# A change to a kernel

A Trainium2 kernel in raw Bass for eight cores. Each change is traced through the code before it is run; then its result is given, and at the end why.

## The inputs

From the reference program:

~~~python
kernel_name = 'mk_sandwich_d1_jaxref_2048_308333'
def setup_inputs(seed: int = 0):
    np.random.seed(seed)
    _w = jnp.asarray
    def _L0_attn_setup():
        import jax, jax.numpy as jnp
        import numpy as np
        B, S, DM = (2, 2048, 2048)
        H, KVH, HD = (16, 4, 128)
        REP = H // KVH
        ROPE_BASE = 10000.0
        EPS = 1e-06
        def _rope_tables(seq_len, dim):
            inv_freq = 1.0 / ROPE_BASE ** (jnp.arange(0, dim, 2, dtype=jnp.float32) / dim)
            t = jnp.arange(seq_len, dtype=jnp.float32)
            freqs = jnp.outer(t, inv_freq)
            emb = jnp.concatenate([freqs, freqs], -1)
            return (jnp.cos(emb), jnp.sin(emb))
        def _rotate_half(x):
            d = x.shape[-1] // 2
            return jnp.concatenate([-x[..., d:], x[..., :d]], axis=-1)
        key = jax.random.key(seed)
        k0, k1, k2, k3, k4 = jax.random.split(key, 5)
        w = lambda k, o, i: jax.random.normal(k, (o, i), jnp.float32) * (1.0 / np.sqrt(i))
        return {'x': jax.random.normal(k0, (B, S, DM), jnp.float32), 'Wq': w(k1, H * HD, DM), 'Wk': w(k2, KVH * HD, DM), 'Wv': w(k3, KVH * HD, DM), 'Wo': w(k4, DM, H * HD)}
    _L0_attn_in = _L0_attn_setup()
    def _L0_ffn_setup():
        import jax, jax.numpy as jnp
        import numpy as np
        EPS = 1e-08
        def _quantize(w):
            gamma = jnp.mean(jnp.abs(w))
            return jnp.clip(jnp.round(w / (gamma + EPS)), -1.0, 1.0)
        def _bitlinear(x, w):
            return jnp.matmul(x, _quantize(w).T)
        key = jax.random.key(seed)
        k1, k2, k3, k4 = jax.random.split(key, 4)
        d, h = (2048, 5632)
        x = jax.random.normal(k1, (4, 2048, d), dtype=jnp.float32)
        w1 = jax.random.normal(k2, (h, d), dtype=jnp.float32)
        w2 = jax.random.normal(k3, (h, d), dtype=jnp.float32)
        w3 = jax.random.normal(k4, (d, h), dtype=jnp.float32)
        return {'x': x, 'w1': w1, 'w2': w2, 'w3': w3}
    _L0_ffn_in = _L0_ffn_setup()
    _d = {
        "L0_attn_x": _L0_attn_in["x"],
        "L0_attn_Wq": _L0_attn_in["Wq"],
        "L0_attn_Wk": _L0_attn_in["Wk"],
        "L0_attn_Wv": _L0_attn_in["Wv"],
        "L0_attn_Wo": _L0_attn_in["Wo"],
        "L0_ffn_w1": _L0_ffn_in["w1"],
        "L0_ffn_w2": _L0_ffn_in["w2"],
        "L0_ffn_w3": _L0_ffn_in["w3"],
    }
    _x0 = _d["L0_attn_x"]
    _d["L0_attn_x"] = jax.random.normal(jax.random.fold_in(jax.random.key(seed), 1), (8, 2048, 2048), dtype=_x0.dtype)
    del _x0
    return _d
~~~

## The kernel

This version passes the check below. Parts that the changes do not touch are left out, as marked.

~~~python
import numpy as np
import ml_dtypes
from contextlib import ExitStack
import concourse.bass as bass
import concourse.mybir as mybir
from concourse.bass_utils import run_bass_kernel_spmd
from concourse.alu_op_type import AluOpType as OP
F32 = mybir.dt.float32
BF16 = mybir.dt.bfloat16
FP8 = mybir.dt.float8e4
AF = mybir.ActivationFunctionType
AXL = mybir.AxisListType
BF = ml_dtypes.bfloat16
S, D, HD = 2048, 2048, 128
NT = 16
HFF = 5632
NHC = HFF // 128
NW = HFF * D
# ... lines 19 to 26 stand in the diff
KF = 131072
VT = 147456
RING = 163840
WB = 180224
CS = 188416
# ... lines 32 to 41 stand in the diff
OD = 40960
class Pieces:
    def __init__(self):
        self.rows = []
        self.at = {}
# ... lines 47 to 53 stand in the diff
            self.at.setdefault(place, []).append(n)
            tot[eng] += 1
            self.cnt.append(dict(tot))
            if kind != "gam":
                self.cast[(kind, idx)] = tot[eng]
        def gamma(place, engs):
            for e in engs:
                k = next(gam, None)
                if k is not None:
                    put(place, e, "gam", k)
# ... lines 64 to 69 left out
        for r in range(NU):
# ... lines 71 to 73 left out
            elif 29 <= r < 33:
                strip = 4 + r - 29
            elif 45 <= r < 49:
                strip = 8 + r - 45
            elif 56 <= r < 60:
                strip = 12 + r - 56
            if strip is not None:
                put(("u", r), "A", "wq", 2 * strip)
                put(("u", r), "A", "wq", 2 * strip + 1)
            elif r >= 68:
# ... lines 84 to 95 stand in the diff
PC = Pieces()
NPC = len(PC.rows)
NRA, NRD = PC.cnt[-1]["A"], PC.cnt[-1]["D"]
def q_unit(r):
    if r < 16:
        return r % 4, r // 4
# ... lines 102 to 140 stand in the diff
            self.prev.append(last[sl])
            last[sl] = n
        self.n = {row: n for n, row in enumerate(self.rows)}
        self.signs, c = {}, 0
        for row in self.rows:
            if row[0] in "qw":
                c += 1
                self.signs[row] = c
SC = Strips()
def build_nc():
    nc = bass.Bass("TRN2", target_bir_lowering=False)
    def ext(name, shape, dt=F32):
        return nc.dram_tensor(name, shape, dt, kind="ExternalInput").ap()
# ... lines 154 to 157 left out
    w1s = ext("w1s", [NHC, 128, 2048])
    w2s = ext("w2s", [NHC, 128, 2048])
    w3s = ext("w3s", [NHC, 128, 2048])
    cosd = ext("cosd", [128, S], BF16)
    sind = ext("sind", [128, S], BF16)
# ... lines 163 to 168 stand in the diff
        psa = ctx.enter_context(nc.psum_tensor("psa", [128, 2048], F32))
        psb = ctx.enter_context(nc.psum_tensor("psb", [128, 2048], F32))
        arena = big[:]
        def sem(name):
            return ctx.enter_context(nc.semaphore(name))
        def f32(off, cols):
            return arena[:, off // 4:off // 4 + cols]
        def b16(off, cols):
            return arena[:, off // 4:off // 4 + cols // 2].bitcast(BF16)
        def f8(off, cols):
            return arena[:, off // 4:off // 4 + cols // 4].bitcast(FP8)
        def bank(k, c0=0, n=512):
            t = psa if k < 4 else psb
            return t[:, 512 * (k % 4) + c0:512 * (k % 4) + c0 + n]
        def bank16(k):
            return bank(k).bitcast(BF16)
        def after(eng, s, n):
            if n > 0:
                eng.wait_ge(s, n)
        q_all = b16(Q0, 16 * S).rearrange("p (h t) -> p h t", t=S)
# ... lines 189 to 198 left out
        qb = [b16(TMP + 3072 + 1024 * n, 512) for n in range(2)]
# ... lines 200 to 206 left out
        gcol = f32(FIX + 1024, 220)
        onesf = f32(FIX + 1904, 128)
# ... lines 209 to 216 left out
        gsum = col[:, 16:19]
        thr = col[:, 20:26]
# ... lines 219 to 229 stand in the diff
                b16(HID1, NHC * 256).rearrange("p (h t) -> p h t", t=256)]
        x1d = [f32(X1D + 8192 * n, 2048) for n in range(2)]
        od = [f32(OD + 8192 * n, 2048) for n in range(2)]
        def strip(g, h):
            if g == 3:
                return b16([WB, WB + 4096, KF, KF + 4096][h], 2048)
            return b16(49152 + 4096 * h, 2048)
        def unit_strip(r):
            return strip(None if r < 16 else (r - 16) // 16, r % 4)
        def qchunk(g, i):
            return q_all[:, 4 * g:4 * g + 4, 128 * i:128 * i + 128]
# ... lines 241 to 246 left out
        r_act, r_dve = sem("ring_act"), sem("ring_dve")
        setup = sem("setup")
        a_bn, a_stat, a_ln, a_rstd = sem("a_bn"), sem("a_stat"), sem("a_ln"), sem("a_rstd")
        a_xn, a_tr, a_xnt = sem("a_xn"), sem("a_tr"), sem("a_xnt")
        a_pv, a_v = sem("a_pv"), sem("a_v")
        a_p, a_qb, a_cs, a_rot = sem("a_p"), sem("a_qb"), sem("a_cs"), sem("a_rot")
        a_exp, a_min, a_fin = sem("a_exp"), sem("a_min"), sem("a_fin")
        t_s, t_m, t_nd, t_ln, t_x = sem("t_s"), sem("t_m"), sem("t_nd"), sem("t_ln"), sem("t_x")
        t_o, t_sc, t_st = sem("t_o"), sem("t_sc"), sem("t_st")
        t_kt, t_ke = sem("t_kt"), sem("t_ke")
        xr_ld = [sem(f"xr_ld{n}") for n in range(2)]
        x1_st = [sem(f"x1_st{n}") for n in range(2)]
        b_u, b_cp, b_bn, b_st1, b_ln1 = sem("b_u"), sem("b_cp"), sem("b_bn"), sem("b_st1"), sem("b_ln1")
        b_r1, b_nm, b_xb, b_x1 = sem("b_r1"), sem("b_nm"), sem("b_xb"), sem("b_x1")
# ... lines 261 to 269 stand in the diff
        x1_ld = [sem(f"x1_ld{n}") for n in range(2)]
# ... lines 271 to 280 stand in the diff
            return 4 if t == NT - 1 else 1
        ND = [sum(parts(t) for t in range(k)) for k in range(NT + 1)]
        block = ctx.enter_context(nc.Block())
        @block.sync
        def _(sp):
            def load_piece(n):
                _, kind, k = PC.rows[n]
                if kind == "wv":
                    src = wv[k]
                elif kind == "wk":
                    src = wqk[k // 2, k % 2]
                elif kind == "wq":
                    src = wqk[4 + k // 2, k % 2]
                elif kind == "wo":
                    src = wo[k // 2, k % 2]
                else:
                    w = w1s if k < 88 else w2s
                    src = w[(k % 88) // 2, :, 1024 * (k % 2):1024 * (k % 2) + 1024]
# ... lines 299 to 307 left out
            sp.dma_start(out=cst_t, in_=cst).then_inc(c_ld, 16)
            load_pieces(("x", 0))
            sp.wait_ge(a_xn, 9)
            sp.dma_start(out=cos_t, in_=cosd).then_inc(cs_ld, 16)
            sp.dma_start(out=sin_t, in_=sind).then_inc(cs_ld, 16)
            for i in range(1, NT):
# ... lines 314 to 316 left out
            for n in range(4):
                load_pieces(("t", n))
# ... lines 319 to 327 stand in the diff
                if p is None:
# ... lines 329 to 351 stand in the diff
                sp.dma_start(out=x1d[t % 2], in_=x1s[128 * t:128 * t + 128, :]).then_inc(x1_ld[t % 2], 16)
# ... lines 353 to 359 stand in the diff
            load_x1(0)
            sp.dma_start(out=hbuf[1], in_=hids[1]).then_inc(h_ld[1], 16)
            load_x1(1)
            for t in range(2, NT):
                if t % 2 == 0 and t + 2 < NT:
                    sp.wait_ge(d_u, 4 * t)
                    sp.dma_start(out=hbuf[(t // 2 + 1) % 2], in_=hids[t // 2 + 1]).then_inc(
                        h_ld[(t // 2 + 1) % 2], 16)
                load_x1(t)
            sp.wait_ge(y_st[0], 16 * 8)
            sp.wait_ge(y_st[1], 16 * (7 + 4))
        @block.gpsimd
        def _(pool):
            for i in range(NT):
                if 1 <= i < 4:
                    pool.wait_ge(r_act, (2, 4, 6)[i - 1])
                after(pool, a_xn, i - 3)
# ... lines 377 to 380 left out
            for i in range(NT):
                pool.wait_ge(b_x1, i + 1)
                pool.dma_start(out=x1s[128 * i:128 * i + 128, :], in_=ob[i % 2]).then_inc(x1_st[i % 2], 16)
# ... lines 384 to 393 stand in the diff
                    pool.wait_ge(d_y, ND[t] + k + 1)
                    pool.dma_start(out=y[128 * t:128 * t + 128, n * k:n * k + n],
                                   in_=od[t % 2][:, n * k:n * k + n]).then_inc(y_st[t % 2], 16)
        @block.tensor
        def _(pe):
            def transposes(src, banks, s, first_wait):
                for half in range(2):
                    first_wait(half)
                    for k in range(8):
                        d = 8 * half + k
                        mm = pe.transpose(bank16(banks[half])[:, 128 * k:128 * k + 128],
# ... lines 405 to 510 left out
            for n in range(7):
# ... lines 512 to 527 left out
                for oc in oc_at[n]:
                    pe.wait_ge(r_act, PC.cast[("wo", 2 * oc + 1)])
                    for b in ([0, 3], [0, 1, 3])[n] if n < 2 else range(4):
                        mm = wo_mm(0, oc, b, b)
# ... lines 532 to 541 left out
            for i in range(1, NT):
# ... lines 543 to 545 left out
                for b in range(4):
                    u = 4 * i + b
                    after(pe, b_cp, u - 5)
                    for oc in range(16):
                        mm = wo_mm(i, oc, b, u)
                    mm.then_inc(b_u, 1)
# ... lines 552 to 610 stand in the diff
                                mm.then_inc(d_u, 1)
                    continue
# ... lines 613 to 615 left out
                if t == 1:
                    pe.wait_ge(c_hid, 4 * NHC)
                for b in range(4):
                    after(pe, d_cp, 4 * (t - 2) + b + 1)
                    for hc in range(NHC):
                        mm = ffn2_mm(t, b, hc)
                    mm.then_inc(d_u, 1)
        @block.scalar
        def _(act):
            def use_pieces(place, lo=0, hi=9):
                for n in PC.of(place, "A")[lo:hi]:
                    _, kind, k = PC.rows[n]
                    act.wait_ge(r_ld[n % 4], 16 * (n // 4 + 1))
                    src = ring[n % 4]
# ... lines 630 to 632 left out
                    if kind == "wv":
                        dst = wvb[:, 1024 * k:1024 * k + 1024]
                    elif kind == "wk":
                        dst = strip(None, k // 2)[:, 1024 * (k % 2):1024 * (k % 2) + 1024]
# ... lines 637 to 722 left out
            def evict2(i):
                for half in range(2):
                    act.wait_ge(b_tr, 2 * i + half + 1)
                    act.copy(q_all[:, 8 * half:8 * half + 8, 128 * i:128 * i + 128],
                             hv(bank16(((5, 6) if i < 15 else (3, 7))[half]))).then_inc(b_xnt, 1)
            def signs(row):
                kind, k = row
                n = SC.n[row]
                c = SC.signs[row]
# ... lines 732 to 751 stand in the diff
                act.activation(sb, src, AF.Sign, bias=thr[:, 2 * w + 1:2 * w + 2]).then_inc(c_sgn, 1)
            for b in range(4):
                copy_o(0, b)
            use_pieces(("b", 0))
            for i in range(1, NT + 1):
# ... lines 757 to 760 left out
                if i < NT:
                    copy_o(i, 0)
                    copy_o(i, 1)
                rstd_x1(i - 1)
                if i < NT:
# ... lines 766 to 807 stand in the diff
                act.activation(lnv[0], mv[0][:, 1:2], AF.Ln, bias=eps_ln4).then_inc(d_ln, 1)
                act.wait_ge(d_ln, t + 1)
# ... lines 810 to 827 left out
        def _(dve):
# ... lines 829 to 930 left out
            def threshold(w, bk, n):
                dve.wait_ge(g_mm, n)
                dve.tensor_scalar(thr[:, 2 * w:2 * w + 1], bank(bk, 0, 1), 0.5 / NW, 0.5 * EPS_Q,
                                  OP.mult, OP.add)
                dve.tensor_scalar(thr[:, 2 * w + 1:2 * w + 2], bank(bk, 0, 1), -0.5 / NW, -0.5 * EPS_Q,
                                  OP.mult, OP.add).then_inc(g_thr, 1)
            def norm2(i):
                dve.wait_ge(b_r2, i + 1)
                if i >= 2:
                    dve.wait_ge(b_tr, 2 * (i - 1))
                else:
                    dve.wait_ge(a_p, NU)
                dve.tensor_scalar(xnb[i % 2], ob[i % 2], mv2[:, 0:1], rstd2,
                                  OP.subtract, OP.mult).then_inc(b_xn, 1)
            for b in range(3):
# ... lines 946 to 952 stand in the diff
                neg_mean(i - 1)
                x1_tile(i - 1)
# ... lines 955 to 1018 stand in the diff
            def finish(t):
# ... lines 1020 to 1022 left out
                dve.tensor_scalar(nmr, mv[0][:, 0:1], rstd[0], -1.0, OP.mult, OP.mult).then_inc(d_nm, 1)
                n = D // parts(t)
                for k in range(parts(t)):
                    dve.wait_ge(d_xb, ND[t] + k + 1)
                    dve.scalar_tensor_tensor(od[t % 2][:, n * k:n * k + n], od[t % 2][:, n * k:n * k + n],
                                             rstd[0], x1d[t % 2][:, n * k:n * k + n],
                                             OP.mult, OP.add).then_inc(d_y, 1)
# ... lines 1030 to 1073 left out
~~~

## The check

Each version is built for the chip and then run in the instruction-level simulator with its race detector on. The run must end, and the outputs must be finite and agree with the reference within bounds. A version can fail by a data race, a semaphore race, a deadlock, NaN or inf, wrong values, a read of memory that it has not written, or a refusal by the build. The simulator fills memory that was never written with NaN and refuses most reads of bytes that still belong to an earlier tile.

## Change 1, to the kernel above

~~~diff
--- before.py
+++ after.py
@@ -19,8 +19,7 @@
 EPS_LN, EPS_ATT, EPS_Q = 1e-5, 1e-6, 1e-8
 NU = 80
 LAG = 22
-NA = 11
-NW2A = 28
+NPAIR = 44
 ARENA_F32 = 52984
 Q0 = 0
 XN = 65536
@@ -32,10 +31,17 @@
 TMP = 196608
 FIX = 208896
 W3Q = 65536
-HIDO = 155648
-QS = 188416
-SB = 200704
-SIG = 204800
+TX = 65536
+GATE = 114688
+PU = KF + 6144
+WS1 = KF
+QS1 = VT
+HIDO = VT + 8192
+QS0 = 188416
+WS0 = 196608
+EARLY = 196608
+W3T = 202752
+SB = 204800
 HID0 = 163840
 HID1 = 0
 X1D = 24576
@@ -47,7 +53,7 @@
         self.cnt = []
         self.cast = {}
         tot = {"A": 0, "D": 0}
-        gam = iter(range(88 + 2 * NW2A))
+        gam = iter(range(176))
         def put(place, eng, kind, idx):
             n = len(self.rows)
             self.rows.append((eng, kind, idx))
@@ -84,12 +90,12 @@
                 put(("u", r), "A", "wo", 2 * (r - 68))
                 put(("u", r), "A", "wo", 2 * (r - 68) + 1)
             else:
-                gamma(("u", r), "AD")
+                gamma(("u", r), "ADA" if r >= 33 and r % 2 else "AD")
         for n in range(4):
             put(("t", n), "A", "wo", 24 + 2 * n)
             put(("t", n), "A", "wo", 25 + 2 * n)
         for i in range(NT):
-            gamma(("b", i), "ADAD" if i < 2 else "ADA")
+            gamma(("b", i), "ADAD")
         assert next(gam, None) is None
     def of(self, place, eng):
         return [n for n in self.at.get(place, []) if self.rows[n][0] == eng]
@@ -102,39 +108,49 @@
     return 4 + 4 * ((r - 16) // 16) + r % 4, (r // 4) % 4
 def upd_count(j):
     return 15 * (j // 16) + min(j % 16 + 1, 15)
-SEQ = ([2 * h for h in range(NA)] + [2 * h + 1 for h in range(NA)] + list(range(2 * NA, 2 * NHC)))
-POS = {s: p for p, s in enumerate(SEQ)}
-UNITS = [(0, 0), (0, 1), (0, 2), (2, 0), (2, 1), (2, 2), (0, 3), (2, 3)]
-for _s in SEQ[2:]:
-    UNITS += [(_s, _t) for _t in range(4)]
-UIDX = {u: n for n, u in enumerate(UNITS)}
-GATES = [(s // 2, t) for s, t in UNITS if s % 2 == 0]
-GIDX = {g: n for n, g in enumerate(GATES)}
-def unit_bank(s, tb):
-    return 4 * ((s // 2 if s // 2 < NA else s) % 2) + tb
-PREV_USER = {}
-_last = {}
-for _u in UNITS:
-    PREV_USER[_u] = _last.get(unit_bank(*_u))
-    _last[unit_bank(*_u)] = _u
-NG2 = NHC - NW2A
-G2_AT = {p: [NW2A + 2 * p, NW2A + 2 * p + 1] for p in range(NG2 // 2)}
-G3_AT = {p: [k for k in range(3 * (p - 8) // 2, 3 * (p - 7) // 2) if k < NHC] for p in range(8, 40)}
-P_G2, P_G3 = 9, 40
-Q3_AT = {p: [p - 42] for p in range(42, 42 + NHC)}
+PLAIN = [(0, 0), (0, 1), (0, 2), (1, 0), (1, 1), (1, 2), (0, 3), (1, 3)]
+ORDER = [(1, 0), (6, 0), (5, 0), (1, 1), (6, 1), (5, 1), (7, 0), (2, 0), (4, 0), (7, 1), (3, 0),
+         (2, 1), (4, 1), (3, 1)]
+OUTS = [(1, 2), (0, 0), (1, 0), (1, 3), (0, 2), (0, 1), (1, 1), (0, 3)]
+BANKS = {1: 0, 2: 0, 6: 1, 7: 1, 5: 2, 3: 2, 4: 3}
+NCU = 8 + 14 * (NPAIR - 1)
+def strip_of(p):
+    return (p // 2) % 2, 2 * (p // 4) + p % 2
+def done_u(m, prod, j):
+    return 8 + 14 * (m - 1) + ORDER.index((prod, j)) + 1
+def end_u(m):
+    return 8 + 14 * m
+def nth(m, j):
+    return 2 * (m - 1) + j + 1
+def hid_n(m, k, tb):
+    return 8 * ((m - 1) // 2) + OUTS.index((k, tb)) + 1
+def sig_n(m, k, tb):
+    return 8 * (m // 2 - 1) + OUTS.index((k, tb)) + 1
+G3_AT, Q3_AT = {}, {}
+_k = 0
+for _m in range(1, 19):
+    G3_AT[_m] = list(range(_k, min(_k + (2 if _m % 2 else 3), NHC)))
+    _k += len(G3_AT[_m])
+P_G3 = 19
+for _m in range(20, 42):
+    Q3_AT[_m] = [2 * (_m - 20), 2 * (_m - 20) + 1]
+G3_NTH, _c = {}, {0: 0, 1: 0}
+for _m in G3_AT:
+    for _k in G3_AT[_m]:
+        _c[_m % 2] += 1
+        G3_NTH[_k] = (_m % 2, _c[_m % 2])
 class Strips:
     def __init__(self):
-        self.rows = [("q", 0), ("q", 1), ("q", 2), ("q", 3)]
-        for p in range(2 * NHC):
-            self.rows += [("h", k) for k in G2_AT.get(p, [])]
-            self.rows += [("g", k) for k in G3_AT.get(p, [])]
-            self.rows += [("w", k) for k in Q3_AT.get(p + 1, [])]
-            if p + 4 < 2 * NHC:
-                self.rows.append(("q", p + 4))
+        self.rows = [("q", p) for p in range(4)]
+        for m in range(1, NPAIR):
+            if m + 1 < NPAIR:
+                self.rows += [("q", 2 * m + 2), ("q", 2 * m + 3)]
+            self.rows += [("g", k) for k in G3_AT.get(m, [])]
+            self.rows += [("w", k) for k in Q3_AT.get(m, [])]
         self.slot, self.use, self.prev = [], [], []
-        seen, last = [0, 0, 0], [None, None, None]
+        seen, last = [0] * 4, [None] * 4
         for n in range(len(self.rows)):
-            sl = n % 2 if n < 4 else (n - 2) % 3
+            sl = 3 if n < 2 else (n - 2) % 3
             seen[sl] += 1
             self.slot.append(sl)
             self.use.append(seen[sl])
@@ -163,6 +179,7 @@
     cst = ext("cst", [128, 512], BF16)
     y = nc.dram_tensor("y", [S, D], F32, kind="ExternalOutput").ap()
     x1s = nc.dram_tensor("x1s", [S, D], F32, kind="Internal").ap()
+    w3f = nc.dram_tensor("w3f", [NHC, 128, 2048], FP8, kind="Internal").ap()
     hids = nc.dram_tensor("hids", [8, 128, NHC, 256], BF16, kind="Internal").ap()
     with ExitStack() as ctx:
         big = ctx.enter_context(nc.sbuf_tensor("arena", [128, ARENA_F32], F32))
@@ -219,11 +236,17 @@
         wo_t = b16(XN, 16 * 2048).rearrange("p (c o) -> p c o", o=2048)
         ob = [f32(KF + 8192 * n, 2048) for n in range(2)]
         xr = [f32(VT + 8192 * n, 2048) for n in range(2)]
-        cring = [f32(RING + 8192 * n, 2048) for n in range(3)]
-        qst = [b16(QS + 4096 * n, 2048) for n in range(3)]
+        cring = [f32(RING + 8192 * n, 2048) for n in range(3)] + [f32(EARLY, 2048)]
+        qop = [[b16(q + 4096 * k, 2048) for k in range(2)] for q in (QS0, QS1)]
+        wsum = [[b16(w + 2048 * k, 1024) for k in range(3)] for w in (WS0, WS1)]
         sb = b16(SB, 2048)
-        sig = [f32(SIG + 2048 * n, 512) for n in range(2)]
-        gate = [f32(W3Q + 8192 * n, 2048) for n in range(NA)]
+        w3t = f8(W3T, 2048)
+        tx = {k: b16(TX + 16384 * n, 8192).rearrange("p (d t) -> p d t", t=1024)
+              for n, k in enumerate((1, 2, 4))}
+        gate = [[f32(GATE + 2048 * (4 * k + tb), 512) for tb in range(4)] for k in range(2)]
+        p1 = [f32(PU + 2048 * j, 512) for j in range(2)]
+        u2 = [f32(PU + 4096 + 2048 * j, 512) for j in range(2)]
+        u3 = f32(PU + 8192, 512)
         hout = [b16(HIDO + 4096 * n, 2048) for n in range(2)]
         w3q = f8(W3Q, NHC * 2048).rearrange("p (h o) -> p h o", o=2048)
         hbuf = [b16(HID0, NHC * 256).rearrange("p (h t) -> p h t", t=256),
@@ -261,9 +284,16 @@
         b_bn2, b_st2, b_ln2, b_r2 = sem("b_bn2"), sem("b_st2"), sem("b_ln2"), sem("b_r2")
         b_xn, b_tr, b_xnt = sem("b_xn"), sem("b_tr"), sem("b_xnt")
         g_sum, g_mm, g_thr = sem("g_sum"), sem("g_mm"), sem("g_thr")
-        s_ld = [sem(f"strip_ld{n}") for n in range(3)]
-        c_sgn, c_q, c_g2, c_g3 = sem("c_sgn"), sem("c_q"), sem("c_g2"), sem("c_g3")
-        c_u, c_sig, c_hid = sem("c_u"), sem("c_sig"), sem("c_hid")
+        s_ld = [sem(f"strip_ld{n}") for n in range(4)]
+        c_sgn, c_q = sem("c_sgn"), sem("c_q")
+        c_g3 = [sem("c_g3_dve"), sem("c_g3_act")]
+        c_u, c_sig0, c_sig, c_hid = sem("c_u"), sem("c_sig0"), sem("c_sig"), sem("c_hid")
+        s_t = sem("s_t")
+        s_p1, s_u2, s_u3 = sem("s_p1"), sem("s_u2"), sem("s_u3")
+        s_c22, s_c21, s_c12 = sem("s_c22"), sem("s_c21"), sem("s_c12")
+        w_s1, w_s2, c_w = sem("w_s1"), sem("w_s2"), sem("c_w")
+        w_st = sem("w3_st")
+        w_ld = [sem(f"w3_ld{n}") for n in range(6)]
         h_st = [sem(f"hid_st{n}") for n in range(2)]
         h_ld = [sem(f"hid_ld{n}") for n in range(2)]
         h_first = sem("hid_first")
@@ -271,10 +301,6 @@
         d_u, d_cp, d_bn, d_st, d_ln = sem("d_u"), sem("d_cp"), sem("d_bn"), sem("d_st"), sem("d_ln")
         d_r, d_nm, d_xb, d_y = sem("d_r"), sem("d_nm"), sem("d_xb"), sem("d_y")
         y_st = [sem(f"y_st{n}") for n in range(2)]
-        def gate_tile(hc, tb):
-            if hc < NA:
-                return gate[hc][:, 512 * tb:512 * tb + 512]
-            return sig[(4 * hc + tb) % 2]
         BR = [0, 1, 2, 7, 3, 4]
         PB = [1, 2, 0]
         def parts(t):
@@ -319,9 +345,8 @@
             def load_strip(n):
                 kind, k = SC.rows[n]
                 if kind == "q":
-                    src = (w1s if SEQ[k] % 2 == 0 else w2s)[SEQ[k] // 2]
-                elif kind == "h":
-                    src = w2s[k]
+                    w, hc = strip_of(k)
+                    src = (w1s, w2s)[w][hc]
                 else:
                     src = w3s[k]
                 p = SC.prev[n]
@@ -329,23 +354,29 @@
                     if SC.slot[n] < 2:
                         sp.wait_ge(r_act, NRA)
                         sp.wait_ge(r_dve, NRD)
+                    elif SC.slot[n] == 2:
+                        sp.wait_ge(b_tr, 32)
                     else:
-                        sp.wait_ge(b_tr, 32)
-                elif SC.rows[p][0] == "h":
-                    sp.wait_ge(c_g2, SC.rows[p][1] - NW2A + 1)
+                        sp.wait_ge(b_u, 8)
+                        sp.wait_ge(b_cp, 8)
                 elif SC.rows[p][0] == "g":
-                    sp.wait_ge(c_g3, SC.rows[p][1] + 1)
+                    who, c = G3_NTH[SC.rows[p][1]]
+                    sp.wait_ge(c_g3[who], c)
                 else:
                     sp.wait_ge(c_sgn, SC.signs[SC.rows[p]])
                 sl = SC.slot[n]
                 sp.dma_start(out=cring[sl], in_=src).then_inc(s_ld[sl], 16)
             for i in range(NT):
+                if i == 9:
+                    load_strip(0)
+                if i == 14:
+                    load_strip(1)
                 load_pieces(("b", i))
-            for n in range(len(SC.rows)):
+            for n in range(2, len(SC.rows)):
                 load_strip(n)
             def load_x1(t):
                 if t < 2:
-                    sp.wait_ge(c_u, len(UNITS))
+                    sp.wait_ge(c_u, NCU)
                     sp.wait_ge(x1_st[t], 128)
                 else:
                     sp.wait_ge(d_y, ND[t - 1])
@@ -353,7 +384,21 @@
             sp.wait_ge(h_st[0], 16 * 20)
             sp.wait_ge(h_st[1], 16 * 20)
             sp.wait_ge(c_sgn, 2 * NHC + NHC)
+            sp.wait_ge(c_g3[0], 44 - 18)
+            sp.wait_ge(c_g3[1], 18)
             sp.dma_start(out=hbuf[0][:, 0:40], in_=hids[0, :, 0:40]).then_inc(h_first, 16)
+            def load_w3(n, lo, hi):
+                sp.dma_start(out=w3q[:, lo:hi], in_=w3f[lo:hi].rearrange("h p o -> p h o")).then_inc(w_ld[n], 16)
+            sp.wait_ge(w_st, 16 * NHC)
+            sp.wait_ge(c_u, done_u(NPAIR - 1, 5, 1))
+            load_w3(0, 0, 8)
+            load_w3(1, 8, 16)
+            sp.wait_ge(c_u, done_u(NPAIR - 1, 4, 1))
+            load_w3(2, 16, 24)
+            sp.wait_ge(c_u, NCU)
+            sp.wait_ge(c_hid, 4 * NHC)
+            for n in range(3, 6):
+                load_w3(n, 8 * n, min(8 * n + 8, NHC))
             sp.wait_ge(h_st[0], 16 * 22)
             sp.wait_ge(h_st[1], 16 * 22)
             sp.dma_start(out=hbuf[0][:, 40:44], in_=hids[0, :, 40:44]).then_inc(h_ld[0], 16)
@@ -384,10 +429,22 @@
                 if i + 2 < NT:
                     pool.dma_start(out=xr[i % 2], in_=x0[128 * (i + 2):128 * (i + 3), :]).then_inc(
                         xr_ld[i % 2], 16)
-            for hc in range(NHC):
-                pool.wait_ge(c_hid, 4 * hc + 4)
+            def store_hid(m, k):
+                hc = 2 * (m // 2) + k
+                pool.wait_ge(c_hid, max(hid_n(m, k, tb) for tb in range(4)))
                 pool.dma_start(out=hids[:, :, hc, :].rearrange("a p t -> p a t"),
-                               in_=hout[hc % 2].rearrange("p (a t) -> p a t", t=256)).then_inc(h_st[hc % 2], 16)
+                               in_=hout[k].rearrange("p (a t) -> p a t", t=256)).then_inc(h_st[k], 16)
+            def store_w3(k):
+                pool.wait_ge(c_q, SC.signs[("w", k)])
+                pool.dma_start(out=w3f[k], in_=w3t).then_inc(w_st, 16)
+            for m in range(1, NPAIR + 1):
+                if m >= 2 and (m - 1) % 2 == 1:
+                    store_hid(m - 1, 1)
+                    store_hid(m - 1, 0)
+                for k in Q3_AT.get(m - 1, [])[1:]:
+                    store_w3(k)
+                for k in Q3_AT.get(m, [])[:1]:
+                    store_w3(k)
             for t in range(NT):
                 n = D // parts(t)
                 for k in range(parts(t)):
@@ -552,59 +609,95 @@
                 if i == 1:
                     pe.wait_ge(t_x, 64)
                     pe.wait_ge(t_st, 60)
-                if i == 13:
-                    pe.wait_ge(b_xnt, 24)
+                if i == 10:
+                    pe.wait_ge(b_xnt, 18)
                     pe.wait_ge(g_sum, 1)
                     pe.matmul(bank(5, 0, 1), onesf, gsum[:, 0:1], start=True, stop=True).then_inc(g_mm, 1)
                     pe.wait_ge(g_thr, 1)
                 t2(i - 1, (5, 6))
-            for s, tb in UNITS:
-                p = POS[s]
-                if (s, tb) == (2, 1):
+            def sum_mm(bk, w):
+                pe.wait_ge(g_sum, w + 1)
+                pe.matmul(bank(bk, 0, 1), onesf, gsum[:, w:w + 1], start=True, stop=True).then_inc(g_mm, 1)
+            for k, tb in PLAIN:
+                if (k, tb) == (0, 0):
+                    pe.wait_ge(b_xnt, 24)
+                if (k, tb) == (0, 1):
+                    pe.wait_ge(b_xnt, 30)
+                    sum_mm(5, 1)
+                if (k, tb) == (1, 1):
                     t2(15, (3, 7))
-                if (s, tb) == (0, 0):
-                    pe.wait_ge(b_xnt, 24)
-                if (s, tb) == (2, 1):
-                    pe.wait_ge(b_xnt, 30)
-                if (s, tb) == (0, 3):
+                    pe.wait_ge(g_thr, 2)
+                if (k, tb) == (0, 3):
                     pe.wait_ge(b_xnt, 32)
-                if s == 0 and tb < 3:
+                if k == 0 and tb < 3:
                     pe.wait_ge(b_cp, 61 + tb)
                 if tb == 0:
-                    pe.wait_ge(c_q, SC.signs[("q", p)])
-                prev = PREV_USER[(s, tb)]
-                if prev is not None:
-                    if prev[0] % 2 == 0:
-                        pe.wait_ge(c_sig, GIDX[(prev[0] // 2, tb)] + 1)
-                    else:
-                        pe.wait_ge(c_hid, 4 * (prev[0] // 2) + tb + 1)
-                if p == P_G2 and tb == 2:
-                    pe.wait_ge(c_sig, GIDX[(p - 1, 0)] + 1)
-                    pe.wait_ge(g_sum, 2)
-                    pe.matmul(bank(0, 0, 1), onesf, gsum[:, 1:2], start=True, stop=True).then_inc(g_mm, 1)
-                if p == P_G2 + 1 and tb == 0:
-                    pe.wait_ge(g_thr, 2)
-                if p == P_G3 and tb == 2:
-                    pe.wait_ge(c_hid, 4 * (p // 2 - 1) + 1)
-                    pe.wait_ge(g_sum, 3)
-                    pe.matmul(bank(4, 0, 1), onesf, gsum[:, 2:3], start=True, stop=True).then_inc(g_mm, 1)
-                if p == P_G3 + 1 and tb == 0:
-                    pe.wait_ge(g_thr, 3)
+                    pe.wait_ge(c_q, k + 1)
                 for d in range(16):
-                    mm = pe.matmul(bank(unit_bank(s, tb)), qst[p % 3][:, 128 * d:128 * d + 128],
+                    mm = pe.matmul(bank(4 * k + tb), qop[0][k][:, 128 * d:128 * d + 128],
                                    q_all[:, d, 512 * tb:512 * tb + 512], start=(d == 0), stop=(d == 15))
                 mm.then_inc(c_u, 1)
+            def weights(m, prod):
+                qa, qb = qop[m % 2]
+                s1, s2, s4 = wsum[m % 2]
+                return {1: qa[:, 0:1024], 2: qa[:, 1024:2048], 3: s4, 4: qb[:, 1024:2048], 5: s1, 6: s2,
+                        7: qb[:, 0:1024]}[prod]
+            def tokens(prod, j, d):
+                if prod in (4, 5, 6):
+                    return tx[{5: 1, 6: 2, 4: 4}[prod]][:, d, 512 * j:512 * j + 512]
+                c = 512 * j + (1024 if prod in (3, 7) else 0)
+                return q_all[:, d + (8 if prod in (2, 3) else 0), c:c + 512]
+            def bank_free(m, prod, j):
+                first = {1: (j, 0), 6: (j, 1), 5: (j, 2), 4: (j, 3)}
+                if prod == 2:
+                    pe.wait_ge(s_p1, nth(m, j))
+                elif prod == 7:
+                    pe.wait_ge(s_u2, nth(m, j))
+                elif prod == 3:
+                    pe.wait_ge(s_c22, nth(m, j))
+                elif m == 1:
+                    pe.wait_ge(c_sig0, PLAIN.index(first[prod]) + 1)
+                elif prod == 1 and m % 2 == 0:
+                    pe.wait_ge(c_hid, hid_n(m - 1, 0, j))
+                elif prod == 1:
+                    pe.wait_ge(c_sig, sig_n(m - 1, 0, j))
+                elif prod == 6:
+                    pe.wait_ge(s_u3, nth(m - 1, j))
+                elif prod == 5:
+                    pe.wait_ge(s_c12, nth(m - 1, j))
+                else:
+                    pe.wait_ge(s_c21, nth(m - 1, j))
+            t_need = {(5, 0): 1, (6, 0): 2, (4, 0): 3, (5, 1): 4, (6, 1): 5, (4, 1): 6, (7, 0): 7, (7, 1): 8}
+            for m in range(1, NPAIR):
+                pe.wait_ge(c_w, 2 * m)
+                if m == P_G3:
+                    pe.wait_ge(s_c21, nth(m - 1, 0))
+                    sum_mm(3, 2)
+                for prod, j in ORDER:
+                    if m == P_G3 and (prod, j) == (4, 0):
+                        pe.wait_ge(g_thr, 3)
+                    bank_free(m, prod, j)
+                    if m == 1 and (prod, j) in t_need:
+                        pe.wait_ge(s_t, t_need[(prod, j)])
+                    w = weights(m, prod)
+                    for d in range(8):
+                        mm = pe.matmul(bank(4 * j + BANKS[prod]), w[:, 128 * d:128 * d + 128], tokens(prod, j, d),
+                                       start=(d == 0 and prod in (1, 4, 5, 6)),
+                                       stop=(d == 7 and prod in (2, 3, 4, 7)), skip_group_check=True)
+                    mm.then_inc(c_u, 1)
             def ffn2_mm(t, b, hc):
                 return pe.matmul(bank(4 * (t % 2) + b), hbuf[(t // 2) % 2][:, hc, 128 * (t % 2):128 * (t % 2) + 128],
                                  w3q[:, hc, 512 * b:512 * b + 512], start=(hc == 0), stop=(hc == NHC - 1))
             for t in range(NT):
                 if t == 0:
-                    pe.wait_ge(c_sig, 4 * NHC)
-                    pe.wait_ge(c_q, 3 * NHC)
+                    pe.wait_ge(c_hid, hid_n(NPAIR - 1, 0, 2))
+                    pe.wait_ge(s_c21, nth(NPAIR - 1, 0))
                     pe.wait_ge(h_first, 16)
                     for hc in range(NHC):
                         if hc == 40:
                             pe.wait_ge(h_ld[0], 16)
+                        if hc % 8 == 0:
+                            pe.wait_ge(w_ld[hc // 8], 16)
                         for b in range(4):
                             mm = ffn2_mm(0, b, hc)
                             if hc == NHC - 1:
@@ -732,20 +825,21 @@
                 act.wait_ge(s_ld[SC.slot[n]], 16 * SC.use[n])
                 src = cring[SC.slot[n]]
                 if kind == "q":
-                    w = SEQ[k] % 2
-                    if k == 0:
-                        act.wait_ge(g_thr, 1)
-                    if k == NA:
-                        act.wait_ge(g_thr, 2)
-                    if k >= 3:
-                        act.wait_ge(c_u, max(UIDX[(SEQ[k - 3], t)] for t in range(4)) + 1)
-                    dst = qst[k % 3]
+                    m = k // 2
+                    w = m % 2
+                    if k % 2 == 0 and m < 2:
+                        act.wait_ge(g_thr, m + 1)
+                    if m == 1:
+                        act.wait_ge(b_x1, 15)
+                    elif m >= 2:
+                        act.wait_ge(c_u, end_u(m - 2))
+                    dst = qop[m % 2][k % 2]
                 else:
                     w = 2
                     if k == 0:
                         act.wait_ge(g_thr, 3)
-                        act.wait_ge(c_hid, 4 * NA)
-                    dst = w3q[:, k]
+                    after(act, w_st, 16 * k)
+                    dst = w3t
                 act.activation(dst, src, AF.Sign, bias=thr[:, 2 * w:2 * w + 1],
                                saturate=False if kind == "w" else None)
                 after(act, c_q, c - 1)
@@ -766,42 +860,77 @@
                     copy_o(i, 2)
                     copy_o(i, 3)
                     use_pieces(("b", i))
-                if i >= 14:
-                    signs(("q", i - 14))
-            def sigmoid(hc, tb):
-                n = 4 * hc + tb
-                act.wait_ge(c_u, UIDX[(2 * hc, tb)] + 1)
-                if hc >= NA:
-                    act.wait_ge(c_hid, n - 1)
-                if (hc, tb) in ((8, 0), (9, 0)):
-                    act.wait_ge(x1_st[hc - 8], 128)
-                act.activation(gate_tile(hc, tb), bank(unit_bank(2 * hc, tb)), AF.Sigmoid).then_inc(c_sig, 1)
-            for tb in range(3):
-                sigmoid(0, tb)
+                if i in (12, 15):
+                    signs(("q", i // 15))
+            def sigmoid0(k, tb):
+                act.wait_ge(c_u, PLAIN.index((k, tb)) + 1)
+                act.activation(gate[k][tb], bank(4 * k + tb), AF.Sigmoid).then_inc(c_sig0, 1)
+            def keep_p1(m, j):
+                act.wait_ge(c_u, done_u(m, 1, j))
+                if m == 1:
+                    act.wait_ge(x1_st[1], 128)
+                    act.wait_ge(x1_st[0], 128)
+                    act.wait_ge(b_xn, 16)
+                elif m % 2 == 0:
+                    act.wait_ge(c_hid, hid_n(m - 1, 1, 2 + j))
+                else:
+                    act.wait_ge(s_u3, nth(m - 1, j))
+                act.copy(p1[j], bank(4 * j)).then_inc(s_p1, 1)
+            def sigmoid(m, k, tb):
+                if m % 2:
+                    return
+                j = tb % 2
+                if (k, tb // 2) == (0, 0):
+                    act.wait_ge(c_u, done_u(m, 2, j))
+                    act.wait_ge(c_hid, hid_n(m - 1, k, tb))
+                    src = bank(4 * j)
+                else:
+                    made = {(1, 1): s_c22, (1, 0): s_c21, (0, 1): s_c12}[(k, tb // 2)]
+                    act.wait_ge(made, nth(m, j))
+                    src = gate[k][tb]
+                act.activation(gate[k][tb], src, AF.Sigmoid).then_inc(c_sig, 1)
+            def abs_sum(k):
+                n = SC.n[("g", k)]
+                act.wait_ge(s_ld[SC.slot[n]], 16 * SC.use[n])
+                src = cring[SC.slot[n]]
+                act.activation(src, src, AF.Abs, accum_out=gcol[:, 176 + k:177 + k]).then_inc(c_g3[1], 1)
+            sigmoid0(0, 0)
+            sigmoid0(0, 1)
+            signs(("q", 2))
+            sigmoid0(0, 2)
+            sigmoid0(1, 0)
             evict2(15)
-            for hc, tb in GATES[3:8]:
-                sigmoid(hc, tb)
-            for p in range(1, 2 * NHC):
-                hc = SEQ[p] // 2
-                if p >= 2 and SEQ[p] % 2 == 0:
-                    sigmoid(hc, 0)
-                    sigmoid(hc, 1)
-                elif p > 2 * NA:
-                    sigmoid(hc, 2)
-                    sigmoid(hc, 3)
-                if p + 2 < 2 * NHC:
-                    signs(("q", p + 2))
-                if 2 <= p < NA:
-                    sigmoid(hc, 2)
-                    sigmoid(hc, 3)
-                for k in Q3_AT.get(p, []):
-                    signs(("w", k))
+            signs(("q", 3))
+            for k, tb in PLAIN[4:]:
+                sigmoid0(k, tb)
+            for m in range(1, NPAIR):
+                w3 = Q3_AT.get(m, [])
+                keep_p1(m, 0)
+                if m >= 2:
+                    sigmoid(m - 1, 0, 3)
+                if m + 1 < NPAIR:
+                    signs(("q", 2 * m + 2))
+                keep_p1(m, 1)
+                if m + 1 < NPAIR:
+                    signs(("q", 2 * m + 3))
+                if w3:
+                    signs(("w", w3[0]))
+                sigmoid(m, 1, 2)
+                sigmoid(m, 0, 0)
+                sigmoid(m, 1, 0)
+                if w3:
+                    signs(("w", w3[1]))
+                for k, tb in OUTS[3:7]:
+                    sigmoid(m, k, tb)
+                if m % 2 == 1:
+                    for k in G3_AT.get(m, []):
+                        abs_sum(k)
             def copy_d(t, b):
                 act.wait_ge(d_u, 4 * t + b + 1)
                 if b == 0:
                     after(act, y_st[t % 2], 16 * (t // 2))
                     if t < 2:
-                        act.wait_ge(c_u, len(UNITS))
+                        act.wait_ge(c_u, NCU)
                 act.copy(od[t % 2][:, 512 * b:512 * b + 512], bank(4 * (t % 2) + b)).then_inc(d_cp, 1)
             def rstd_d(t):
                 act.wait_ge(d_st, t + 1)
@@ -946,7 +1075,7 @@
                 stat_o(0, b)
             use_pieces(("b", 0))
             for i in range(1, NT + 1):
-                if i == 14:
+                if i == 11:
                     threshold(0, 5, 1)
                 stat_o(i - 1, 3)
                 aggr_o(i - 1)
@@ -955,64 +1084,175 @@
                 if i < NT:
                     stat_o(i, 0)
                     stat_o(i, 1)
+                if i == NT:
+                    threshold(1, 5, 2)
                 norm2(i - 1)
                 if i < NT:
                     stat_o(i, 2)
                     use_pieces(("b", i))
-                if i == 12:
+                if i == 15:
+                    dve.wait_ge(r_act, NRA)
+                    dve.wait_ge(r_dve, NRD)
+                    dve.reduce_sum(gsum[:, 1:2], gcol[:, 88:176], axis=AXL.X).then_inc(g_sum, 1)
+                if i == 9:
                     last = max(n for n in range(NPC) if PC.rows[n][1:] == ("gam", 87))
                     dve.wait_ge(r_act, PC.cnt[last]["A"])
                     dve.wait_ge(r_dve, PC.cnt[last]["D"])
                     dve.reduce_sum(gsum[:, 0:1], gcol[:, 0:88], axis=AXL.X).then_inc(g_sum, 1)
-                if i >= 14:
-                    s = i - 14
-                    dve.wait_ge(c_sgn, SC.signs[("q", s)])
-                    dve.tensor_tensor(qst[s % 3], qst[s % 3], sb, OP.add).then_inc(c_q, 1)
+                if i in (12, 15):
+                    s = i // 15
+                    dve.wait_ge(c_sgn, s + 1)
+                    dve.tensor_tensor(qop[0][s], qop[0][s], sb, OP.add).then_inc(c_q, 1)
             def add_signs(row):
                 dve.wait_ge(c_sgn, SC.signs[row])
-                dst = qst[row[1] % 3] if row[0] == "q" else w3q[:, row[1]]
+                kind, k = row
+                dst = qop[(k // 2) % 2][k % 2] if kind == "q" else w3t
                 dve.tensor_tensor(dst, dst, sb, OP.add,
-                                  saturate=None if row[0] == "q" else False).then_inc(c_q, 1)
-            def hidden(hc, tb):
-                dve.wait_ge(c_u, UIDX[(2 * hc + 1, tb)] + 1)
-                dve.wait_ge(c_sig, GIDX[(hc, tb)] + 1)
-                if tb == 0:
-                    after(dve, h_st[hc % 2], 16 * (hc // 2))
-                dve.tensor_tensor(hout[hc % 2][:, 512 * tb:512 * tb + 512], bank(unit_bank(2 * hc + 1, tb)),
-                                  gate_tile(hc, tb), OP.mult).then_inc(c_hid, 1)
-            def abs_sum(row, c, done):
-                n = SC.n[row]
-                dve.wait_ge(s_ld[SC.slot[n]], 16 * SC.use[n])
-                dve.reduce_sum(gcol[:, c:c + 1], cring[SC.slot[n]], axis=AXL.X,
-                               apply_absolute_value=True).then_inc(done, 1)
-            for p in range(2 * NHC):
-                hc, value = SEQ[p] // 2, SEQ[p] % 2 == 1
-                if value:
-                    hidden(hc, 0)
-                    hidden(hc, 1)
-                if p == P_G2:
-                    threshold(1, 0, 2)
-                if p >= 1 and p + 2 < 2 * NHC:
-                    add_signs(("q", p + 2))
-                if value:
-                    hidden(hc, 2)
-                    hidden(hc, 3)
-                for k in G2_AT.get(p, []):
-                    abs_sum(("h", k), 88 + 2 * NW2A + k - NW2A, c_g2)
-                for k in G3_AT.get(p, []):
-                    abs_sum(("g", k), 176 + k, c_g3)
-                if p == P_G2 - 1:
-                    dve.wait_ge(r_act, NRA)
-                    dve.wait_ge(r_dve, NRD)
-                    dve.wait_ge(c_g2, NG2)
-                    dve.reduce_sum(gsum[:, 1:2], gcol[:, 88:176], axis=AXL.X).then_inc(g_sum, 1)
-                if p == P_G3 - 1:
-                    dve.wait_ge(c_g3, NHC)
+                                  saturate=None if kind == "q" else False).then_inc(c_q, 1)
+            def s12(m):
+                qa, qb = qop[m % 2]
+                s1, s2, _ = wsum[m % 2]
+                dve.wait_ge(c_q, SC.signs[("q", 2 * m + 1)])
+                if m == 1:
+                    dve.wait_ge(x1_st[0], 128)
+                dve.tensor_tensor(s1, qb[:, 0:1024], qb[:, 1024:2048], OP.add).then_inc(w_s1, 1)
+                dve.wait_ge(w_s1, m)
+                dve.tensor_tensor(s2, s1, qa[:, 0:1024], OP.subtract).then_inc(w_s2, 1)
+            def s34(m):
+                qa, qb = qop[m % 2]
+                _, s2, s4 = wsum[m % 2]
+                dve.tensor_tensor(qb[:, 0:1024], qa[:, 0:1024], qb[:, 0:1024], OP.subtract).then_inc(c_w, 1)
+                dve.wait_ge(w_s2, m)
+                dve.tensor_tensor(s4, qa[:, 1024:2048], s2, OP.subtract).then_inc(c_w, 1)
+            def t124(j):
+                def quarter(k, n):
+                    return q_all[:, 8 * k:8 * k + 8, 1024 * n + 512 * j:1024 * n + 512 * j + 512]
+                def block(k):
+                    return tx[k][:, :, 512 * j:512 * j + 512]
+                if j == 0:
+                    dve.wait_ge(b_u, 64)
+                dve.wait_ge(b_xnt, 24 + 8 * j)
+                dve.tensor_tensor(block(1), quarter(0, 1), quarter(0, 0), OP.subtract).then_inc(s_t, 1)
+                dve.wait_ge(s_t, 3 * j + 1)
+                dve.tensor_tensor(block(2), quarter(1, 1), block(1), OP.subtract).then_inc(s_t, 1)
+                dve.wait_ge(s_t, 3 * j + 2)
+                dve.tensor_tensor(block(4), block(2), quarter(1, 0), OP.subtract).then_inc(s_t, 1)
+            def t3(j):
+                dve.wait_ge(s_t, 6)
+                dve.wait_ge(c_u, (6, 8)[j])
+                c = 1024 + 512 * j
+                dve.tensor_tensor(q_all[:, 0:8, c:c + 512], q_all[:, 8:16, c:c + 512], q_all[:, 0:8, c:c + 512],
+                                  OP.subtract).then_inc(s_t, 1)
+            def sum_u2(m, j):
+                dve.wait_ge(c_u, done_u(m, 6, j))
+                dve.wait_ge(s_p1, nth(m, j))
+                if m % 2 == 0:
+                    dve.wait_ge(c_hid, hid_n(m - 1, 0, 2 + j))
+                elif m > 1:
+                    dve.wait_ge(s_c12, nth(m - 1, j))
+                dve.tensor_tensor(u2[j], bank(4 * j + 1), p1[j], OP.add).then_inc(s_u2, 1)
+            def sum_u3(m, j):
+                dve.wait_ge(c_u, done_u(m, 7, j))
+                last = m if j else m - 1
+                if last % 2:
+                    dve.wait_ge(c_hid, hid_n(last, 1, 1 - j))
+                elif last:
+                    dve.wait_ge(s_c21, nth(last, 1 - j))
+                dve.tensor_tensor(u3, bank(4 * j + 1), p1[j], OP.add).then_inc(s_u3, 1)
+            def out22(m, j):
+                dve.wait_ge(s_u3, nth(m, j))
+                dst = p1[j] if m % 2 else gate[1][2 + j]
+                if m % 2 == 0:
+                    dve.wait_ge(c_hid, hid_n(m - 1, 1, 2 + j))
+                dve.tensor_tensor(dst, bank(4 * j + 2), u3, OP.add).then_inc(s_c22, 1)
+            def out21(m, j):
+                dve.wait_ge(c_u, done_u(m, 4, j))
+                dst = u3 if m % 2 else gate[1][j]
+                if m % 2:
+                    dve.wait_ge(s_c22, nth(m, j))
+                else:
+                    dve.wait_ge(c_hid, hid_n(m - 1, 1, j))
+                dve.tensor_tensor(dst, u3, bank(4 * j + 3), OP.subtract).then_inc(s_c21, 1)
+            def out12(m, j):
+                dve.wait_ge(c_u, done_u(m, 3, j))
+                dst = u2[j] if m % 2 else gate[0][2 + j]
+                dve.wait_ge(s_u2, nth(m, j))
+                if m % 2 == 0:
+                    dve.wait_ge(c_hid, hid_n(m - 1, 0, 2 + j))
+                dve.tensor_tensor(dst, bank(4 * j + 2), u2[j], OP.add).then_inc(s_c12, 1)
+            def hidden(m, k, tb):
+                if m % 2 == 0:
+                    return
+                j = tb % 2
+                if (k, tb // 2) == (0, 0):
+                    dve.wait_ge(c_u, done_u(m, 2, j))
+                    src = bank(4 * j)
+                else:
+                    made, src = {(1, 1): (s_c22, p1[j]), (1, 0): (s_c21, u3), (0, 1): (s_c12, u2[j])}[(k, tb // 2)]
+                    dve.wait_ge(made, nth(m, j))
+                if m == 1:
+                    dve.wait_ge(c_sig0, 8)
+                else:
+                    dve.wait_ge(c_sig, sig_n(m - 1, k, tb))
+                    dve.wait_ge(h_st[k], 16 * (m // 2))
+                dve.tensor_tensor(hout[k][:, 512 * tb:512 * tb + 512], src, gate[k][tb], OP.mult).then_inc(c_hid, 1)
+            def abs_sum(m, n0, n1):
+                if m % 2:
+                    return
+                for k in G3_AT.get(m, [])[n0:n1]:
+                    n = SC.n[("g", k)]
+                    dve.wait_ge(s_ld[SC.slot[n]], 16 * SC.use[n])
+                    dve.reduce_sum(gcol[:, 176 + k:177 + k], cring[SC.slot[n]], axis=AXL.X,
+                                   apply_absolute_value=True).then_inc(c_g3[0], 1)
+            t124(0)
+            add_signs(("q", 2))
+            add_signs(("q", 3))
+            s12(1)
+            s34(1)
+            t124(1)
+            t3(0)
+            t3(1)
+            for m in range(1, NPAIR + 1):
+                if m >= 2:
+                    out12(m - 1, 1)
+                    hidden(m - 1, 0, 3)
+                if m == NPAIR:
+                    break
+                sum_u2(m, 0)
+                for k in Q3_AT.get(m - 1, [])[1:]:
+                    add_signs(("w", k))
+                if m + 1 < NPAIR:
+                    add_signs(("q", 2 * m + 2))
+                sum_u2(m, 1)
+                if m + 1 < NPAIR:
+                    add_signs(("q", 2 * m + 3))
+                    s12(m + 1)
+                sum_u3(m, 0)
+                out22(m, 0)
+                if m + 1 < NPAIR:
+                    s34(m + 1)
+                hidden(m, 1, 2)
+                hidden(m, 0, 0)
+                out21(m, 0)
+                abs_sum(m, 0, 1)
+                hidden(m, 1, 0)
+                sum_u3(m, 1)
+                out22(m, 1)
+                for k in Q3_AT.get(m, [])[:1]:
+                    add_signs(("w", k))
+                hidden(m, 1, 3)
+                out12(m, 0)
+                hidden(m, 0, 2)
+                hidden(m, 0, 1)
+                out21(m, 1)
+                hidden(m, 1, 1)
+                abs_sum(m, 1, 3)
+                if m == P_G3 - 1:
+                    dve.wait_ge(c_g3[0], 26)
+                    dve.wait_ge(c_g3[1], 18)
                     dve.reduce_sum(gsum[:, 2:3], gcol[:, 176:220], axis=AXL.X).then_inc(g_sum, 1)
-                if p == P_G3:
-                    threshold(2, 4, 3)
-                for k in Q3_AT.get(p, []):
-                    add_signs(("w", k))
+                if m == P_G3 - 1:
+                    threshold(2, 3, 3)
             def stat_d(t, b):
                 dve.wait_ge(d_cp, 4 * t + b + 1)
                 bn(od[t % 2], stats[0], b, d_bn)
~~~

### Trace

1. The diff, in order.
- Constants: a Strassen-Winograd layout. TX 65536, GATE 114688, WS1 at KF, PU at KF+6144, QS1 at VT, HIDO at VT+8192, QS0 188416, WS0/EARLY 196608, W3T 202752, SB 204800.
- Pieces: 176 gamma pieces in place of 144, with more per place.
- Tables: PLAIN, ORDER, OUTS, BANKS and counting helpers. Strips gains a fourth slot, used by n<2.
- DRAM `w3f`, new views, new semaphores.
- SP: strip waits, early strips at i=9 and i=14, w3 reloads.
- Pool: stores of hid and w3.
- PE: threshold sums move to i=10, PLAIN and m=19; seven-product loop; FFN2 waits.
- ACT and DVE: signs, sigmoids, S and T sums, combination of products, abs sums.

2. Space. TX has three blocks of 16384, 65536..114688. GATE has eight of 2048, to 131072. WS1 runs to 137216, p1 to 141312, u2 to 145408, u3 to 147456, QS1 to 155648, HIDO to 163840. Cring 0..2 end at 188416, QS0 at 196608, WS0 at 202752, W3T at 204800, SB at 208896=FIX. EARLY ends at 204800. Regions of one phase do not overlap.

3. Piece supply. The assert needs 176. The b places give 64. If the omitted lines make one strip block of four units, 52 units give 104, and odd r from 33 to 67 less 45, 47, 57, 59 add 14: 182. Those lines are left out, so this is only consistent, not proved. Gamma 87 falls in the units, ahead of DVE i=9.

4. Early thresholds: can the moved sums cycle? PE i=10 waits `b_xnt, 18` (tile 8) and g_sum 1 from DVE i=9, uses bank 5, then waits g_thr 1, which DVE gives at i=11. Tile 10's matmuls precede it, so DVE reaches i=11. ACT signs q0 at i=12 follow. SP's strip 1 at i=14 needs c_sgn 1, from ACT i=12, whose pieces are already loaded. For w2, DVE i=15 sums after NRA/NRD; PE sums at PLAIN (0,1) after b_xnt 30; DVE i=16 thresholds before norm2(15), which PE does not need before (1,1). Bank 5 is next written at (1,1), after `pe.wait_ge(g_thr, 2)`. No cycle.

5. EARLY and SB during the output projection. Strip 0 waits b_u 8 and b_cp 8. The full list of TMP users is left out; the printed lines show no live reader there after that.

6. Algebra. Weights: S1=A21+A22, S2=S1-A11, S3=A11-A21 (in place over A21), S4=A12-S2. Tokens: T1=B12-B11, T2=B22-T1, T4=T2-B21, T3=B22-B12 over B12. Bank 0 ends as P1+P2, bank 1 as P6+P7, bank 2 as P5+P3, bank 3 as P4. `out22`=P5+U3, `out21`=U3-P4, `out12`=P5+P3+U2. These are the Winograd outputs. Products 2, 7 and 3 run without start in a bank that 1, 6 or 5 opened with start. The Trainium skill's PSUM page says a matmul without `first_mm` adds where the bit is set, and allows a synchronised read in the middle of a group. No other start hits those banks in between.

7. T3 overwrites B12: does anyone still need it? `(6, 8)[j]` covers PLAIN (1,2), sixth, and (1,3), eighth; being last on their columns they cover k=0 too. T1 and T2 are done by `s_t, 6`. Later products use B11, B21, B22, T. Closed.

8. m=1 areas. TX overlays wo_t; `b_u, 64` closes it. Gates overlay its tail; c_u 1 follows all wo matmuls on PE. WS1 overlays ob[0]: `x1_st[0], 128`. p1 and u2 overlay both ob: keep_p1 waits both stores and b_xn 16, and sum_u2 waits s_p1. QS1 over xr[0]: b_x1 15, tile 14 being its last user. HIDO over xr[1] is written by DVE after it read tile 15.

9. Counts in DVE order. hidden runs (1,2),(0,0),(1,0),(1,3),(0,2),(0,1),(1,1),(0,3), equal to OUTS; sigmoid matches, with (0,3) in the next m. At m=43 hid_n ends at 8*21+8=176=4*44. c_q order: w[1] of m-1, q, q, w[0] of m, the order of SC.rows. G3: nine odd pairs give 18, even ones 26, as waited.

10. Banks between pairs. Bank 0 is freed by c_hid for an odd predecessor and by c_sig for an even one; bank 1 by s_u3, bank 2 by s_c12, bank 3 by s_c21; at m=1 by c_sig0 with index (j,0..3)=bank 4j+n. out22 has no c_u wait of its own, but s_u3 follows product 7, which ORDER places after 5. PE completes matmuls in order. Closed.

11. Scratch reuse at m=2 and 3. p1 at m=2 waits hidden(1,1,2+j), the reader of C22 kept in p1. u3 for j=1 waits out21(m,0) or hidden(m,1,0). u2 waits hidden or s_c12. Even outputs wait hidden of m-1 before writing the gates. wsum and qop of m+1 wait `end_u(m - 1)` through signs and c_q.

12. Deadlock, middle trip m=20. ACT: keep_p1, sigmoid(19) returns, q42, q43, w0, then w1, which needs w_st 16. Pool at m=20 does store_hid(19), then w0 once DVE adds it after out22(20,1). DVE adds w1 at m=21 after sum_u2(21,0), for which ACT does keep_p1(21,0) first. ACT's q44 waits that add. No cycle. At m=18 DVE's threshold waits PE's m=19 sum, which needs c_w 38 and s_c21 (18,0), both already issued. Strip slots: q9 waits g3, summed at the end of DVE m=2, which does not need q9.

13. Tail. Blocks 0 and 1 of w3 load over tx[1], tx[2] after product (5,1), (6,1) being earlier; block 2 over tx[4] after (4,1); the rest after NCU and c_hid 176. `w_st, 16 * NHC` orders the DRAM read. Each w3 store is alone in flight, as the next sign waits for it. FFN2 t=0 uses banks 0..3: hid_n(43,0,2) covers 0, 1, 2, and s_c21 bank 3.

14. Legality. Every combining op has one PSUM input. Abs with accum_out writes in place in cring, and c_g3[1] holds the refill.

15. Accuracy: T1, T2, T3 and T4 are rounded to bf16 again, while the S values are small exact integers. The error grows by a small factor; the bound itself is not printed.

16. Weighing: no fault follows from the printed lines. The riskiest access is u3, single and shared by both j, closed by `dve.wait_ge(c_hid, hid_n(last, 1, 1 - j))` and its s_c21 twin. Left over are the bf16 rounding and hidden users of TMP. A pass is expected.

Verdict before the run: it passes the check (chance of passing: 78 in 100).

### Result

The version passed the check. It also gave the right result on a Trainium2 chip.

## Why change 1 passed

A near version failed with a data race:

~~~text
RaceCondition: Single-core race (core 0)
WRITE(arena) without proper synchronization with prior op READ(arena) that updates x1_st0 to 128, but this WRITE only waited on x1_st0 >= 112. The prior op is SDMA packets on SWDGE queue 0 (qPoolDynamic) engines 0,1,2,3,4,5,6,7,8,9,10,11,12,13,14,15 (#46 on engine 0).
Prior Instruction I-1061 :  PL DMACopy out=[dt.float32@x1s_set+3670016:[[2048, 128], [1, 2048]]] in=[dt.float32@arena_set+32768:[[52984, 128], [1, 2048]]] queue=qPoolDynamic mode=Copy oob_is_err=True cce_op=AluOpType.bypass single_packet=False ant_dge_precooked=False  update:S[x1_st0]+=16
[cut]
~~~

From that version to this one (the hunks that bear on the fault; 3 others are left out):

~~~diff
--- before.py
+++ after.py
@@ -1113,4 +1114,6 @@
                 s1, s2, _ = wsum[m % 2]
                 dve.wait_ge(c_q, SC.signs[("q", 2 * m + 1)])
+                if m == 1:
+                    dve.wait_ge(x1_st[0], 128)
                 dve.tensor_tensor(s1, qb[:, 0:1024], qb[:, 1024:2048], OP.add).then_inc(w_s1, 1)
                 dve.wait_ge(w_s1, m)
~~~

An easy place to break is the placing of the new `wsum[1]` on `KF`, where `ob[0]` lay. `s1`, `s2` and `s4` of odd pairs fill bytes 131072 to 137216. Pool's last store from `ob[0]`, tile 14, may still be reading there when DVE reaches `s12(1)`. These lines hold it:

`if m == 1:`
`dve.wait_ge(x1_st[0], 128)`

Even tiles 0 to 14 make eight stores of 16 each, so 128 means that the last one has completed. ACT guards `p1[0]`, the rest of `ob[0]`, with its own wait in `keep_p1`, but that lies after the sign of strip 3 and so cannot cover `s12(1)`.

The near version lacked the DVE wait. In its message, source offset 32768 fp32 is byte 131072, and destination 3670016 / 2048 is row 1792, tile 14. The write had waited only for 112, seven stores. The message's visible part does not name the writer. It is likely the `s1` add, since `s2` and `s4` follow it on DVE. Where the 112 comes from is not printed.

The rule is the Trainium skill's: DMA completion is known only from the full semaphore count. The message applies it. No chip run without the wait is shown.

The trace in hindsight. Step 8 decided it: "WS1 overlays ob[0]: `x1_st[0], 128`" is exactly the near version's missing order. Step 16 ranked `u3` as the riskiest access instead; the reported read is in `ob[0]`, while `u3` starts at 145408, inside `ob[1]`.

Recounted: 52 × 2 + 14 + 64 = 182 gamma places, 26 + 18 = 44 strips, `hid_n` ending at 176.

Step 3 rested on a left-out strip block, step 5 on unseen TMP users, step 15 on an unprinted bound. The pass settles the build assert and, for this run, the TMP reuse and the bf16 rounding; the chip result also came out right.

To carry over. When a change lays new compute scratch over a buffer that DMA stores still read, check that the first writing engine itself waits for the last store's full count, or waits for work that another engine did after such a wait, not the count left from an earlier reuse, and that another engine's wait does not come too late to cover it.
